# A change to a kernel

A Trainium2 kernel in Tile. Each change is traced through the code before it is run; then its result is given, and at the end why.

## The inputs

From the reference program:

~~~python
kernel_name = 'mk_conv_seq_d2_conv_nchw256_46142e'
def setup_inputs(seed: int = 0):
    np.random.seed(seed)
    _w = jnp.asarray
    def _rec_inputs():
        import jax
        import jax.numpy as jnp
        _gk = jax.random.key(seed)
        x = 7.22e-05 + 1 * jax.random.normal(jax.random.fold_in(_gk, 1), (8, 256, 64, 64), jnp.float32)
        return x
    x = _rec_inputs()
    def _L0_conv_setup():
        import jax, jax.numpy as jnp
        import numpy as np
        B, C, H, W = (8, 256, 64, 64)
        HEADS = 8
        R = 4
        EPS = 1e-06
        key = jax.random.key(seed)
        ks = jax.random.split(key, 6)
        s = lambda k, shape: jax.random.normal(k, shape, jnp.float32) * 0.02
        return {'x': jax.random.normal(ks[0], (B, C, H, W), jnp.float32), 'w_q': s(ks[1], (C, C)), 'w_kv': s(ks[2], (2 * C, C)), 'w_sr': s(ks[3], (C, C, R, R)), 'norm_g': jnp.ones((C,), jnp.float32), 'norm_b': jnp.zeros((C,), jnp.float32), 'w_out': s(ks[4], (C, C)), 'gamma_s': jnp.ones((1,), jnp.float32)}
    _L0_conv_all = _L0_conv_setup()
    _L0_conv_in = {k: v for k, v in _L0_conv_all.items() if k in ('w_q', 'w_kv', 'w_sr', 'norm_g', 'norm_b', 'w_out', 'gamma_s', )}
    del _L0_conv_all
    def _L1_conv_setup():
        import jax, jax.numpy as jnp
        import numpy as np
        DIM = 8
        ATT_EPS = 1e-15
        BN_EPS = 1e-06
        def _relu_linear_att(ms, H, W):
            B = ms.shape[0]
            d = DIM
            qkv = ms.reshape(B, -1, 3 * d, H * W).transpose(0, 1, 3, 2)
            q = jax.nn.relu(qkv[..., :d])
            k = jax.nn.relu(qkv[..., d:2 * d])
            v = qkv[..., 2 * d:]
            v = jnp.pad(v, ((0, 0), (0, 0), (0, 0), (0, 1)), constant_values=1.0)
            kv = jnp.einsum('bhnd,bhne->bhde', k, v)
            out = jnp.einsum('bhnd,bhde->bhne', q, kv)
            out = out[..., :-1] / (out[..., -1:] + ATT_EPS)
            return out.transpose(0, 1, 3, 2).reshape(B, -1, H, W)
        key = jax.random.key(seed)
        ks = jax.random.split(key, 6)
        B, C, H, W = (8, 256, 64, 64)
        td = 256
        return {'x': jax.random.normal(ks[0], (B, C, H, W), jnp.float32), 'w_qkv': jax.random.normal(ks[1], (3 * td, C), jnp.float32) * 0.05, 'w_dw': jax.random.normal(ks[2], (3 * td, 1, 5, 5), jnp.float32) * 0.05, 'w_pw': jax.random.normal(ks[3], (96, 8, 8), jnp.float32) * 0.05, 'w_proj': jax.random.normal(ks[4], (C, 2 * td), jnp.float32) * 0.05, 'bn_gamma': jnp.ones((C,), jnp.float32), 'bn_beta': jnp.zeros((C,), jnp.float32), 'bn_mean': jnp.zeros((C,), jnp.float32), 'bn_var': jnp.ones((C,), jnp.float32)}
    _L1_conv_all = _L1_conv_setup()
    _L1_conv_in = {k: v for k, v in _L1_conv_all.items() if k in ('w_qkv', 'w_dw', 'w_pw', 'w_proj', 'bn_gamma', 'bn_beta', 'bn_mean', 'bn_var', )}
    del _L1_conv_all
    return {
        "x": x,
        "L0_conv_w_q": _L0_conv_in["w_q"],
        "L0_conv_w_kv": _L0_conv_in["w_kv"],
        "L0_conv_w_sr": _L0_conv_in["w_sr"],
        "L0_conv_norm_g": _L0_conv_in["norm_g"],
        "L0_conv_norm_b": _L0_conv_in["norm_b"],
        "L0_conv_w_out": _L0_conv_in["w_out"],
        "L0_conv_gamma_s": _L0_conv_in["gamma_s"],
        "L1_conv_w_qkv": _L1_conv_in["w_qkv"],
        "L1_conv_w_dw": _L1_conv_in["w_dw"],
        "L1_conv_w_pw": _L1_conv_in["w_pw"],
        "L1_conv_w_proj": _L1_conv_in["w_proj"],
        "L1_conv_bn_gamma": _L1_conv_in["bn_gamma"],
        "L1_conv_bn_beta": _L1_conv_in["bn_beta"],
        "L1_conv_bn_mean": _L1_conv_in["bn_mean"],
        "L1_conv_bn_var": _L1_conv_in["bn_var"],
    }
~~~

## The kernel

This version passes the check below. Parts that the changes do not touch are left out, as marked.

~~~python
from contextlib import ExitStack
from types import SimpleNamespace
import concourse.bass as bass
import concourse.tile as tile
from concourse import mybir
from concourse._compat import with_exitstack
from concourse.masks import make_identity
F32 = mybir.dt.float32
AF = mybir.ActivationFunctionType
ALU = mybir.AluOpType
AX = mybir.AxisListType
P = 128
C = 256
HH = WW = 64
HW = HH * WW
R = 4
NB = HH // R
NB2 = 2 * NB
NK = NB * NB
HEADS = 8
D0 = C // HEADS
D1 = 8
NH = P // D1
KS = 5
QB = 512
NG = HW // QB
LN_EPS = 1e-6
BN_EPS = 1e-6
ATT_EPS = 1e-15
E_BUFS = 12
SUM_MAX = 1e17
INVERSE_MAX = 1e25
PW = WW + KS - 1
RS = 16
NS = HH // RS
BR = QB // WW
PE_TAPS = 6
# ... lines 38 to 54 left out
):
    nc = tc.nc
    B = x.shape[0]
    const = ctx.enter_context(tc.tile_pool(name="g_const", bufs=1))
    xpool = ctx.enter_context(tc.tile_pool(name="g_xpool", bufs=2))
    one = ctx.enter_context(tc.tile_pool(name="g_one", bufs=1))
    two = ctx.enter_context(tc.tile_pool(name="g_two", bufs=2))
    psum = ctx.enter_context(tc.tile_pool(name="g_psum", bufs=1, space=bass.MemoryType.PSUM))
    def bank(name):
        return psum.tile([P, 512], F32, tag="mm", name=name, bufs=4)
    def load_x(b):
        xt = xpool.tile([P, 2, HW], F32, tag="x", name=f"x_g")
        src = x[b].rearrange("(c p) n -> p c n", p=P)
        for i in range(4):
            n = HW // 4
            nc.sync.dma_start(xt[:, :, i * n : (i + 1) * n], src[:, :, i * n : (i + 1) * n])
        return xt
    def load(src, name):
        t = const.tile(list(src.shape), F32, tag=name, name=name)
        nc.sync.dma_start(t, src)
        return t
    wsr = const.tile([P, 2, R * R, C], F32, tag="wsr", name="wsr")
# ... lines 77 to 88 left out
    ident = const.tile([P, P], F32, tag="ident", name="ident")
    make_identity(nc, ident)
    mean_w = const.tile([P, P], F32, tag="mean_w", name="mean_w")
    nc.vector.memset(mean_w, 1.0 / C)
    mhalf = const.tile([P, 2], F32, tag="mhalf", name="mhalf")
    nc.vector.memset(mhalf, -0.5)
    wbd = const.tile([P, 6, P], F32, tag="wbd", name="wbd")
# ... lines 96 to 104 left out
    wtap = const.tile([P, 2, PE_TAPS, P], F32, tag="wtap", name="wtap")
# ... lines 106 to 108 left out
    bn = const.tile([P, 3, 2], F32, tag="bn", name="bn")
# ... lines 110 to 115 left out
    def steps(todo):
        for _ in todo:
            pass
    def keys_values(b, xt, kk, vv):
        taps_x = xt.rearrange("p c (i r j s) -> p c i r j s", r=R, s=R, j=WW // R)
        xr = two.tile([P, 2, NK], F32, tag="e", name=f"xr_g", bufs=4)
# ... lines 122 to 143 left out
        sq = two.tile([P, 2, NK], F32, tag="e", name=f"sq_g", bufs=4)
# ... lines 145 to 157 left out
        rstd = two.tile([P, 2, 2], F32, tag="rstd", name=f"rstd_g")
        nc.vector.tensor_scalar_add(rstd[:, 0], var[:, 0:2], LN_EPS)
        nc.gpsimd.tensor_tensor(rstd[:, 1], rstd[:, 0], mhalf, ALU.pow)
        wide = two.tile([P, 2, P], F32, tag="e", name=f"wide_g", bufs=4)
# ... lines 162 to 189 left out
    def layer0(b, xt):
        kk = one.tile([P, 2, NK], F32, tag="kk", name=f"kk_g")
        vv = one.tile([P, 2, C], F32, tag="vv", name=f"vv_g")
        yield from keys_values(b, xt, kk, vv)
        def queries(g, c):
# ... lines 195 to 203 left out
            qs = two.tile([P, QB], F32, tag="q", name=f"q_g_{g}_{c}")
            nc.scalar.mul(qs, ps, D0**-0.5)
            return qs
        def scores(w):
# ... lines 208 to 210 left out
            sc = psum.tile([P, 2, NK], F32, tag="sc", name=f"sc_{u}", bufs=2)
# ... lines 212 to 216 left out
            nmax = two.tile([P, 2], F32, tag="nmax", name=f"nmax_{u}")
            nc.vector.tensor_reduce(nmax, sc, AX.X, ALU.max, negate=True)
            w["e"] = two.tile([P, 2, NK], F32, tag="e", name=f"e_{u}", bufs=4)
# ... lines 220 to 227 left out
        def turned(w):
            u = "_".join(map(str, w["at"]))
            pt = bank(f"et_g_{u}").rearrange("p (k j n) -> p k j n", k=2, j=2)
            for kc in range(2):
                for j in range(2):
                    nc.tensor.transpose(pt[:, kc, j], w["e"][:, j, kc * P : (kc + 1) * P], ident)
            w["et"] = two.tile([P, 2, 2, P], F32, tag="et", name=f"et_g_{u}", bufs=3)
            nc.scalar.copy(w["et"], pt)
        def valued(w):
            g, c, h, bp = w["at"]
            if h == bp == 0:
                w["group"]["av"] = psum.tile([P, 4, 4, D0], F32, tag="av", name=f"av_g_{g}_{c}")
# ... lines 240 to 249 left out
        def normed(w):
            u = f"g_{w['at'][0]}_{w['at'][1]}"
            rsum = two.tile([P, 4, 4], F32, tag="rsum", name=f"rsum_{u}")
            nc.vector.reciprocal(rsum, w["sums"])
            tok = two.tile([P, 4, 4, D0], F32, tag="tok", name=f"tok_{u}", bufs=3)
            nc.vector.tensor_tensor(
                tok, w["group"]["av"], rsum.unsqueeze(3).to_broadcast([P, 4, 4, D0]), ALU.mult
            )
            return tok
        def rows_again(g, c, tok):
            pt = bank(f"a_g_{g}_{c}")
            for blk in range(4):
                nc.tensor.transpose(
                    pt[:, blk * P : (blk + 1) * P], tok[:, blk].rearrange("p h d -> p (h d)"), ident
                )
            a = two.tile([P, QB], F32, tag="att", name=f"att_g_{g}_{c}")
            nc.scalar.copy(a, pt)
            return a
        def added(g, att):
            cols = slice(g * QB, (g + 1) * QB)
            for oc in range(2):
                ps = bank(f"o_g_{g}_{oc}")
                for c in range(2):
                    nc.tensor.matmul(
                        ps, wout[:, c, oc * P : (oc + 1) * P], att[c], start=(c == 0), stop=(c == 1)
                    )
                nc.vector.scalar_tensor_tensor(
                    xt[:, oc, cols], ps, gam[:, 0:1], xt[:, oc, cols], ALU.mult, ALU.add
                )
# ... lines 279 to 281 left out
        for n in range(len(order) + 6):
            if n < len(order):
                g, c, h, bp = order[n]
                if n % per == 0:
                    u = f"g_{g}_{c}"
                    sums = two.tile([P, 4, 4], F32, tag="sums", name=f"sums_{u}")
# ... lines 288 to 306 left out
    def qkv_strip(b, xt, chunk, s, made):
        u = f"g_{chunk}_{s}"
        st = two.tile([P, RS + 4, PW], F32, tag="strip", name=f"strip_{u}", bufs=4)
# ... lines 310 to 334 left out
    def tap_view(st, tap, row, rows):
        dy, dx = tap // KS, tap % KS
        return st[:, row + dy : row + dy + rows, dx : dx + WW]
    def depthwise(st, dw, chunk, which):
        for i, tap in enumerate(which):
            src, w = tap_view(st, tap, 0, RS), wdw[:, chunk, tap : tap + 1]
            if i == 0:
                nc.vector.tensor_scalar_mul(dw, src, w)
            else:
                nc.vector.scalar_tensor_tensor(dw, src, w, dw, ALU.mult, ALU.add)
            yield
    def inside(name, st, func):
        flat = two.tile([P, RS * WW], F32, tag="flat", name=name)
        nc.scalar.activation(
            flat.rearrange("p (r w) -> p r w", w=WW), st[:, 2 : RS + 2, 2 : PW - 2], func
        )
        return flat
    def kv_sums(b, t, s, strips, dws, sums, kvm):
        if s == 0:
            sums[t] = psum.tile([P, 2, C], F32, tag="kv", name=f"kv_g_{t}")
# ... lines 355 to 358 left out
        for i in range(n_tiles):
# ... lines 360 to 370 left out
            kt = two.tile([P, 2, P], F32, tag="kt", name=f"kt_{u}")
            nc.scalar.activation(kt, pt[:, :, 0], AF.Relu)
            vt = two.tile([P, 2, P + 1], F32, tag="vt", name=f"vt_{u}")
# ... lines 374 to 385 left out
        if s == NS - 1:
            for src in range(2):
                m = one.tile([P, P + NH], F32, tag=f"kvm{t}{src}", name=f"kvm_g_{t}_{src}")
# ... lines 389 to 392 left out
    def apply(b, s, xt, strips, dws, kvm):
# ... lines 394 to 411 left out
        for k in range(RS // BR):
            u = f"g_{s}_{k}"
            att = one.tile([P, 4, QB], F32, tag="att1", name=f"att1_{u}")
            tok = None
            for i in range(QB // P + 1):
                last, tok = tok, None
                if i < QB // P:
                    tok = two.tile([P, 2, 2, P], F32, tag="tok", name=f"tok1_{u}_{i}", bufs=3)
                    den = two.tile([P, 2, 2, 2, NH], F32, tag="den", name=f"den_{u}_{i}")
# ... lines 421 to 446 left out
            for oc in range(2):
# ... lines 448 to 452 left out
                y = two.tile([P, QB], F32, tag="y", name=f"y_{u}_{oc}")
# ... lines 454 to 459 left out
    def layer1(b, xt):
        jobs = [(2 * part + t, s, taps) for t in range(2) for s in range(NS) for part in (1, 2)]
        jobs += [(t, s, dve_taps) for s in range(NS) for t in range(2)]
        sums, kvm = {}, {}
        use, pace, ready, pair = iter(()), 1.0, [], []
        steps(qkv_strip(b, xt, *jobs[0][:2], ready))
        for n, (chunk, s, which) in enumerate(jobs):
            st = ready.pop()
            dw = two.tile([P, RS, WW], F32, tag="dw", name=f"dw_g_{chunk}_{s}", bufs=4)
# ... lines 469 to 497 left out
def phase(dy, dx):
    return dy // 2 * 8 + dx // 2 * 4 + dy % 2 * 2 + dx % 2
@with_exitstack
def first_pass(ctx: ExitStack, tc: tile.TileContext, a, fine, planes, x2d, kd, vd, wtd):
    nc = tc.nc
    B = a.x.shape[0]
    const = ctx.enter_context(tc.tile_pool(name="const", bufs=1))
    nilpool = ctx.enter_context(tc.tile_pool(name="nilpool", bufs=1))
    xpools = [[ctx.enter_context(tc.tile_pool(name=f"xpool{i}{j}", bufs=1)) for j in range(2)] for i in range(2)]
    keys = ctx.enter_context(tc.tile_pool(name="keys", bufs=1))
    made = ctx.enter_context(tc.tile_pool(name="made", bufs=1))
    two = ctx.enter_context(tc.tile_pool(name="two", bufs=2))
    rest = ctx.enter_context(tc.tile_pool(name="rest", bufs=2))
    halves = ctx.enter_context(tc.tile_pool(name="halves", bufs=1))
    psum_early = ctx.enter_context(tc.tile_pool(name="psum_early", bufs=1, space=bass.MemoryType.PSUM))
    psum = ctx.enter_context(tc.tile_pool(name="psum", bufs=1, space=bass.MemoryType.PSUM))
    def bank(name):
        return psum.tile([P, 512], F32, tag="mm", name=name, bufs=5)
    def load(src, name):
        consts[name] = (nilpool if name == "wsmall" else const).tile(list(src.shape), F32, tag=name, name=name)
        nc.sync.dma_start(consts[name], src)
    consts, x_tiles = {}, {}
    def new_x(b):
        x_tiles[b] = [
            pool.tile([P, 2, n * QB], F32, tag="x", name=f"x{i}_{b}")
            for i, (pool, n) in enumerate(zip(xpools[b % 2], (6, 2)))
        ]
    def strips(b, s, n=1):
        t, at = (x_tiles[b][0], s) if s < 6 else (x_tiles[b][1], s - 6)
        return t[:, :, at * QB : (at + n) * QB]
    def load_x(b):
        new_x(b)
        for s in range(NG):
            load_strip(b, s)
    def load_strip(b, s):
        src = a.xp[b].rearrange("(c p) n -> p c n", p=P)
        cols = slice(s * QB, (s + 1) * QB)
        nc.sync.dma_start(strips(b, s), src[:, :, cols])
    def load_consts():
        for n, src in (
            ("wq", a.w_q), ("wkv", a.w_kv), ("vec", a.vecs), ("gam", a.gamma_s), ("wout", a.w_out),
            ("wqkv", a.w_qkv), ("wsmall", a.w_small),
        ):
            load(src, n)
        combine_weights()
    combined = halves.tile([P, 3, 4, P], F32, tag="combined", name="combined")
    def combine_weights():
        w = consts["wqkv"].rearrange("p c (j r o) -> p c j r o", j=3, r=2)
        a11, a12, a21, a22 = (w[:, c, :, r] for r in range(2) for c in range(2))
        s1, s2, s3, s4 = (combined[:, :, i] for i in range(4))
        nc.vector.tensor_add(s1, a21, a22)
        nc.vector.tensor_sub(s2, s1, a11)
        nc.vector.tensor_sub(s3, a11, a21)
        nc.vector.tensor_sub(s4, a12, s2)
    ident = const.tile([P, P], F32, tag="ident", name="ident")
    make_identity(nc, ident)
    mean_w = const.tile([P, P], F32, tag="mean_w", name="mean_w")
    nc.vector.memset(mean_w, 1.0 / C)
    ones_w = const.tile([P, D0], F32, tag="ones_w", name="ones_w")
    nc.vector.memset(ones_w, 1.0)
    mhalf = const.tile([P, 2], F32, tag="mhalf", name="mhalf")
    nc.vector.memset(mhalf, -0.5)
    seen = const.tile([P, 4 * B * NG], F32, tag="seen", name="seen")
    nil = nilpool.tile([NB2 + 2, 8 * P], F32, tag="nil", name="nil")
    nc.gpsimd.memset(nil, 0.0)
    def border(b):
        v = vd[b].rearrange("n y x e -> y x n e")
        src = nil.rearrange("p (n e) -> p n e", n=8)
        for i in (0, NB2 + 1):
            tc.keep_in_program_order(nc.sync.dma_start(v[i], src))
            tc.keep_in_program_order(nc.sync.dma_start(v[1 : NB2 + 1, i], src[:NB2]))
    def conv_weights():
        for j in (2, 3, 0, 1):
            wd = made.tile([P, 16, 6, 16], F32, tag="wd", name=f"wd_{j}", bufs=1)
            nc.sync.dma_start(wd[:, :, :4], a.w_big[:, j].rearrange("p g (n f) -> p g n f", n=4))
            tc.keep_in_program_order(nc.vector.tensor_add(wd[:, :, 4:], wd[:, :, 0:4:2], wd[:, :, 1:4:2]))
            for i in range(8):
                w = made.tile([P, 2, 6 * 16, D1], F32, tag="wb", name=f"wb_{j}_{i}", bufs=1)
# ... lines 576 to 587 left out
    def keys_values(b):
        ln = lambda name: keys.tile([P, 2, NK], F32, tag="ln", name=f"{name}_{b}", bufs=3)
        xr = ln("xr")
        ps = psum_early.tile([P, QB], F32, tag="sr", name=f"sr_{b}").rearrange("p (o k) -> p o k", o=2)
        taps = sorted((phase(dy, dx), dy * R + dx) for dy in range(R) for dx in range(R))
        for f, tap in taps:
            w = keys.tile([P, 2, C], F32, tag="wsr", name=f"wsr_{b}_{f}", bufs=4)
# ... lines 595 to 626 left out
        rstd = two.tile([P, 2, 2], F32, tag="rstd", name=f"rstd_{b}")
# ... lines 628 to 641 left out
        kk = two.tile([P, 2, NK], F32, tag="kk", name=f"kk_{b}")
        vv = two.tile([P, 2, C], F32, tag="vv", name=f"vv_{b}")
# ... lines 644 to 660 left out
    def queries(b, s, c):
# ... lines 662 to 670 left out
        qs = two.tile([P, QB], F32, tag="q", name=f"q_{b}_{s}_{c}")
        nc.scalar.copy(qs, ps)
        return qs
    def scores(b, s, c, kc, qs):
# ... lines 675 to 681 left out
        for h in range(4):
            e = two.tile([P, QB], F32, tag="e", name=f"e_{b}_{s}_{c}_{kc}_{h}", bufs=E_BUFS)
# ... lines 684 to 688 left out
    def catch_up():
        was, late[:] = list(late), []
        for f in was:
            f()
    def valued(b, s, c, kc, es):
        if kc == 0:
            sums["av"] = psum_early.tile([P, QB], F32, tag="av", name=f"av_{b}_{s}_{c}")
        for h in range(4):
            cols = slice(h * D0, (h + 1) * D0)
            nc.tensor.matmul(
                sums["av"][cols],
                vvs[b][:, kc, c * P + h * D0 : c * P + (h + 1) * D0],
                es[h],
                start=(kc == 0),
                stop=(kc == 1),
            )
    def joined(es0, es1):
        for h in range(4):
            nc.gpsimd.tensor_tensor(es1[h], es0[h], es1[h], ALU.add)
    def counted(b, s, c, es):
        sums["den"] = psum_early.tile([P, QB], F32, tag="den", name=f"den_{b}_{s}_{c}")
        for h in range(4):
            nc.tensor.matmul(sums["den"][h * D0 : (h + 1) * D0], ones_w, es[h], start=True, stop=True)
    def copied(b, s, c):
        att[b, s, c] = rest.tile([P, QB], F32, tag="att", name=f"att_{b}_{s}_{c}", bufs=4)
        nc.scalar.copy(att[b, s, c], sums["av"])
    def normed(b, s, c):
        den = sums["den"]
        i = 2 * ((b * NG + s) * 2 + c)
        turn = rest.tile([P, NB, D0], F32, tag="rden", name=f"rden_{b}_{s}_{c}", bufs=1)
        one = two.tile([P, NB], F32, tag="one", name=f"one_{b}_{s}_{c}")
        tc.keep_in_program_order(nc.vector.transpose(turn.rearrange("p n d -> p (n d)"), den))
        nc.vector.reciprocal(one, turn[:, :, 0])
        r = rest.tile([P, NB, D0], F32, tag="rall", name=f"rall_{b}_{s}_{c}", bufs=1)
# ... lines 723 to 725 left out
        def noted():
            for k, t in enumerate((turn[:, :, 0], one)):
                copy = two.tile([P, NB], F32, tag="copy", name=f"copy_{b}_{s}_{c}_{k}")
                tc.keep_in_program_order(
                    nc.scalar.activation(copy, t, AF.Copy, accum_out=seen[:, i + k : i + k + 1])
                )
        late.append(noted)
    def added(b, s, att, oc):
        xt, cols = strips(b, s), slice(s * QB, (s + 1) * QB)
        ps = bank(f"o_{b}_{s}_{oc}")
        for c in range(2):
            nc.tensor.matmul(ps, consts["wout"][:, c, oc * P : (oc + 1) * P], att[c], start=(c == 0), stop=(c == 1))
        nc.vector.scalar_tensor_tensor(
            xt[:, oc], ps, consts["gam"][:, 0:1], xt[:, oc], ALU.mult, ALU.add
        )
        nc.sync.dma_start(x2d[b][oc * P : (oc + 1) * P, cols], xt[:, oc])
    quarters = {}
    def differences(b, g):
        x = strips(b, 2 * g, 2).rearrange("p c (h n) -> p c h n", h=2)
        b11, b12, b21, b22 = (x[:, c, h] for c in range(2) for h in range(2))
        t = halves.tile([P, 4, QB], F32, tag="differences", name=f"differences_{b}_{g}", bufs=1)
        t1, t2, t3, t4 = (t[:, i] for i in range(4))
        nc.vector.tensor_sub(t1, b12, b11)
        nc.vector.tensor_sub(t2, b22, t1)
        nc.gpsimd.tensor_tensor(t3, b22, b12, ALU.subtract)
        nc.vector.tensor_sub(t4, t2, b21)
        quarters[b, g] = b11, b21, b22, t1, t2, t3, t4
    def new_stage(b, g, j):
        st = rest.tile([P, 4, NB + 1, NB + 1], F32, tag=f"stage{j % 2}", name=f"stage_{b}_{g}_{j}", bufs=1)
        nc.gpsimd.memset(st[:, :, 0 if g // 2 else NB], 0.0)
        nc.gpsimd.memset(st[:, :, :, 0 if g % 2 else NB], 0.0)
        return st
    def qkv(b, g, pair):
# ... lines 759 to 765 left out
        if pair:
            turned = [
                rest.tile([P, NB // 2, 4, D0], F32, tag=f"turned{j}", name=f"turned_{b}_{g}_{j}", bufs=1) for j in js
            ]
        def product(i, w, x):
            ps = bank(f"qkv_{name}_{i}")
            nc.tensor.matmul(ps, w, x, start=True, stop=True)
            return ps
        def part(i):
            return halves.tile([P, QB], F32, tag=f"part{i}", name=f"part_{name}_{i}", bufs=1)
        def ended(r, h, u, ps, op=ALU.add):
# ... lines 777 to 783 left out
            whole = halves.tile([P, QB], F32, tag="whole", name=f"whole_{name}_{r}_{h}", bufs=6)
            nc.vector.tensor_tensor(whole, u, ps, op)
            def turn():
                tc.keep_in_program_order(
                    nc.vector.transpose(
                        turned[r][:, :, 2 * h : 2 * h + 2].rearrange("p y f e -> p f y e"),
                        whole.rearrange("p (f y e) -> p f y e", f=2, y=NB // 2),
                    )
                )
                if stages:
                    tc.keep_in_program_order(nc.scalar.copy(inside, rows(whole)))
# ... lines 795 to 814 left out
        def ready(r):
            if turned:
                late.append(lambda: stored(r))
            else:
                stored(r)
        u = {}
        def p1():
            ps = product(1, w[:, 0, 0], b11)
            u[1] = part(1)
            nc.scalar.copy(u[1], ps)
        def p2():
            ended(0, 0, u[1], product(2, w[:, 1, 0], b21))
        def p6():
            u[2] = part(2)
            nc.vector.tensor_add(u[2], u[1], product(6, s2, t2))
        def p7():
            u[3] = part(3)
            nc.vector.tensor_add(u[3], u[2], product(7, s3, t3))
        def p4():
            ended(1, 0, u[3], product(4, w[:, 1, 1], t4), ALU.subtract)
        def p5():
            ps = product(5, s1, t1)
            ended(1, 1, u[3], ps)
            u[4] = part(4)
            nc.vector.tensor_add(u[4], u[2], ps)
            ready(1)
        def p3():
            ended(0, 1, u[4], product(3, s4, b22))
            ready(0)
# ... lines 844 to 862 left out
    def qkv_lazy(b, g, pair):
        made = []
        def go(i):
            def run():
                if i == 0:
                    made.extend(qkv(b, g, pair))
                made[i]()
            return run
        return [go(i) for i in range(7)]
# ... lines 872 to 927 left out
    both = halves.tile([P, 2], F32, tag="both", name="both")
# ... lines 929 to 931 left out
    fits = halves.tile([P, 4], F32, tag="fits", name="fits")
# ... lines 933 to 937 left out
def second_pass(ctx: ExitStack, tc: tile.TileContext, a, planes, kd, vd, wtd, kvd, attd):
    nc = tc.nc
    B = a.x.shape[0]
    def pool(name, bufs=1):
        return ctx.enter_context(tc.tile_pool(name=name, bufs=bufs))
    late, const = pool("late2", 2), pool("const2")
    first, second, small, mid, odd, w_taps, pairs, sides, between, third, third_w, w_q, two, more = (
        pool("first2"), pool("second2"), pool("small2", 2), pool("mid2"), pool("odd2"), pool("taps2"),
        pool("pairs2", 2), pool("sides2", 2), pool("between2", 2), pool("third2"), pool("third_w2"), pool("wq2"),
        pool("two2", 2), pool("more2"),
    )
    psums = {
        tag: ctx.enter_context(tc.tile_pool(name=f"psum_{tag}", bufs=1, space=bass.MemoryType.PSUM))
        for tag in ("cv", "raw", "sums", "few", "ng")
    }
    def bank(tag, name, bufs=1, n=512):
        return psums[tag].tile([P, n], F32, tag=tag, name=name, bufs=bufs)
# ... lines 955 to 957 left out
    def load_weights(u, what, g):
        t, k, b = units[u]
        if g == 0:
            home = (second if k % 2 else first) if what else (third_w if k % 2 else w_q)
            wt[t, k, what] = home.tile([P, 4, 6 * P], F32, tag=f"w{what}_{k % 2}", name=f"w{what}_{t}_{k}")
        nc.sync.dma_start(wt[t, k, what][:, g], wtd[2 * what + t][:, 4 * k + g])
    def load_cells(u, what):
        t, k, b = units[u]
        home = (odd if u % 2 else first) if what else (more if u % 2 else third)
        d = home.tile([P, 4, (NB + 1) ** 2], F32, tag=f"d{what}_{u % 2}", name=f"d{what}_{u}")
        nc.sync.dma_start(d, planes[b, 2 * what + t][4 * k : 4 * k + 4].rearrange("g p e -> p g e"))
        grids[u, what] = d.rearrange("p g (y x) -> p g y x", x=NB + 1)
    def load_tokens(u):
        t, k, b = units[u]
        kq = (odd if u % 2 else first).tile([P, 2, 4, P], F32, tag=f"kq_{u % 2}", name=f"kq_{u}")
# ... lines 973 to 977 left out
        vq = (first, odd, second)[u % 3].tile([P, 4, 6 * P], F32, tag=f"vq_{u % 3}", name=f"vq_{u}")
# ... lines 979 to 984 left out
    def paired(u, what):
        d = grids[u, what]
        c = (pairs if what else late).tile([P, 2 + what, 4, (NB + 1) * NB // 2], F32, tag=f"c{what}", name=f"c{what}_{u}")
        v = c.rearrange("p n g (y x) -> p n g y x", x=NB // 2)
        d0, d1, d2 = (d[:, :, :, i : i + NB - 1 : 2] for i in range(3))
        nc.vector.tensor_sub(v[:, 0], d0, d1)
        nc.vector.tensor_sub(v[:, 1], d2, d1)
        if what:
            nc.gpsimd.tensor_copy(v[:, 2], d1)
        cells[u, what] = c
# ... lines 995 to 1000 left out
    def load(home, src, name):
        t = home.tile(list(src.shape), F32, tag=name, name=name)
        nc.sync.dma_start(t, src)
        return t
    taps = []
    def load_taps(t):
        taps.append((more if t else w_taps).tile([P, 4, 36, D1], F32, tag="taps", name=f"taps_{t}"))
        nc.sync.dma_start(taps[t], a.w_taps[:, 4 * t : 4 * t + 4])
# ... lines 1009 to 1014 left out
    ones = const.tile([P, 1], F32, tag="ones", name="ones")
    nc.vector.memset(ones, 1.0)
    eps = late.tile([P, 1], F32, tag="eps", name="eps", bufs=1)
    nc.vector.memset(eps, ATT_EPS)
    kts, reds, raws, mraws, state, few, qs, bds, done = {}, {}, {}, {}, {}, {}, {}, {}, {}
    def reduced(u, what, t):
        r = mid.tile([P, 4, P], F32, tag=f"red_{what}", name=f"red_{what}_{u}", bufs=1)
        nc.gpsimd.tensor_tensor(r, t[0], t[1], ALU.add)
        nc.gpsimd.tensor_tensor(r[:, :2], r[:, :2], r[:, 2:], ALU.add)
        nc.gpsimd.tensor_tensor(r[:, 0], r[:, 0], r[:, 1], ALU.add)
        reds[u, what] = r[:, 0]
    def positive(u):
        kq = kqs[u]
        tc.keep_in_program_order(nc.scalar.activation(kq, kq, AF.Relu))
        reduced(u, "raw", (kq[:, 0], kq[:, 1]))
    def convolve(u, what, i):
# ... lines 1031 to 1033 left out
        for g in range(4):
            for da in range(2):
# ... lines 1036 to 1040 left out
                if what:
                    nc.tensor.matmul(out, x, m, start=(da == 0), stop=(da == 1))
                else:
                    if i == 2:
                        out = out.rearrange("p (y x) -> p y x", y=NB)
                    nc.tensor.matmul(out, m, x, start=(da == 0), stop=(da == 1))
        if i == 2:
            both = (between if what else late).tile([P, QB], F32, tag="both", name=f"both{what}_{u}")
            nc.scalar.copy(both, ps)
            home = (second if u % 2 else sides) if what else two
            r = home.tile([P, 2, 4, P], F32, tag=f"r{what}", name=f"r{what}_{u}", bufs=2 - what)
            state[u, what] = (r, both)
            (kts if what else qs)[u] = r
        else:
            r, both = state[u, what]
            s = sides.tile([P, QB], F32, tag="s", name=f"s{what}_{u}_{i}")
            nc.vector.tensor_add(s, ps, both)
            nc.scalar.activation(r[:, i].rearrange("p h n -> p (h n)"), s, AF.Relu)
    def summed_raw(u):
        kq, vq = kqs.pop(u), vqs[u]
        ps = bank("raw", f"raw_{u}")
        for i in range(8):
# ... lines 1063 to 1072 left out
    def summed(u):
        kt, vq = kts.pop(u), vqs.pop(u)
        kt = kt.rearrange("p q h (n e) -> p q h n e", n=4)
        ps = bank("sums", f"sums_{u}")
# ... lines 1077 to 1086 left out
        t, k, b = units[u]
        reduced(u, "agg", (kt[:, 0].rearrange("p h n e -> p n h e"), kt[:, 1].rearrange("p h n e -> p n h e")))
        p = small.tile([P, 36, D1], F32, tag="p", name=f"p_{u}", bufs=1)
        nc.vector.tensor_mul(p, ps[:, : 36 * D1].rearrange("p (n e) -> p n e", e=D1), taps[t][:, k])
        s = small.tile([P, 2, D1], F32, tag="kv", name=f"kv_{u}")
        nc.vector.tensor_reduce(s[:, 0], p.rearrange("p n e -> p e n"), AX.X, ALU.add)
        x = small.tile([P, D1, D1], F32, tag="mixed", name=f"mixed_{u}")
        nc.vector.tensor_mul(x, mix[:, 4 * t + k], s[:, 0].unsqueeze(1).to_broadcast([P, D1, D1]))
        nc.vector.tensor_reduce(s[:, 1], x, AX.X, ALU.add)
        m = small.tile([P, D0 + 4], F32, tag="m", name=f"m_{u}")
# ... lines 1097 to 1103 left out
    def ended_raw(u):
        t, k, b = units[u]
        ps = raws.pop(u)
        col = ps[:, 64:65]
        nc.tensor.matmul(col, reds.pop((u, "raw")), ones, start=True, stop=True)
        m = small.tile([P, D0 + 1], F32, tag="mraw", name=f"mraw_{u}")
        nc.vector.tensor_copy(m[:, :D0], ps[:, :D0])
        nc.vector.tensor_copy(m[:, D0:], col)
        mraws[u] = m
    def stored_raw(u):
        t, k, b = units[u]
        tc.keep_in_program_order(nc.sync.dma_start(kvd[b, t][:, k], mraws.pop(u)))
    def ended(u):
        few[u] = bank("few", f"few_{u}")
        col, m = few[u][:, :1], state[u, "m"]
        nc.tensor.matmul(col, reds.pop((u, "agg")), ones, start=True, stop=True)
        nc.vector.tensor_scalar_mul(m[:, D0:], msk, col)
    def spread(u):
        ps = few.pop(u)[:, 64 : 64 + D0 + 4]
        nc.tensor.matmul(ps, rep_w, state.pop((u, "m")), start=True, stop=True)
        r = small.tile([P, D0 + 4], F32, tag="rep", name=f"rep_{u}")
        nc.scalar.copy(r, ps)
        bd = two.tile([P, 4, P + 16], F32, tag="bd", name=f"bd_{u}", bufs=3)
        nc.gpsimd.tensor_tensor(
            bd[:, :, :P].rearrange("p h (f e) -> p h f e", e=D1),
            r[:, :D0].rearrange("p (h e) -> p h e", e=D1).unsqueeze(2).to_broadcast([P, 4, 16, D1]),
            pix.unsqueeze(1).unsqueeze(3).to_broadcast([P, 4, 16, D1]),
            ALU.mult,
        )
        nc.gpsimd.tensor_tensor(
            bd[:, :, P:],
            r[:, D0:].unsqueeze(2).to_broadcast([P, 4, 16]),
# ... lines 1136 to 1139 left out
    def applied(u, par):
# ... lines 1141 to 1145 left out
        den = late.tile([P, 2, 4, 16], F32, tag="den", name=f"den_{u}_{par}")
        nc.scalar.activation(den[:, 0], pn[:, :, P : P + 16], AF.Identity, bias=eps)
        nc.vector.reciprocal(den[:, 1], den[:, 0])
        tok = late.tile([P, 16, D0], F32, tag="tok", name=f"tok_{u}_{par}")
        nc.vector.tensor_tensor(
            tok.rearrange("p f (h e) -> p h f e", e=D1),
            pn[:, :, :P].rearrange("p h (f e) -> p h f e", e=D1),
            den[:, 1].unsqueeze(3).to_broadcast([P, 4, 16, D1]),
            ALU.mult,
        )
        if par == 0:
            done[u] = two.tile([P, 16, D0, 2], F32, tag="att", name=f"att_{u}")
        nc.vector.transpose(done[u][:, :, :, par], tok)
    def stored(u):
        t, k, b = units[u]
        c0 = P * t + D0 * k
        src = done.pop(u).rearrange("p f e q -> p (f e q)")
        put = nc.sync.dma_start(attd[b][c0 : c0 + D0].rearrange("c j n -> j c n"), src)
        if u < n_all - 3:
            tc.keep_in_program_order(put)
    positive(0)
    paired(0, 1)
    for u in range(n_all + 3):
        p, q, r = u - 1, u - 2, u - 3
        now, was, conv, out = u < n_all, 0 <= p < n_all, 0 <= q < n_all, 0 <= r < n_all
        if 0 < u < n_all:
            summed_raw(u)
        if 1 < u < n_all - 1:
            load_tokens(u + 1)
        if 0 < p < n_all:
            load_cells(p, 0)
        if was:
            stored_raw(p)
        if r > 0:
            stored(r - 1)
        if was:
            summed(p)
        if now:
            convolve(u, 1, 2)
        if out:
            applied(r, 0)
        if u + 1 < n_all:
            paired(u + 1, 1)
        if now:
            convolve(u, 1, 0)
            if u == 0:
# ... lines 1192 to 1196 left out
        if u == 0:
# ... lines 1198 to 1200 left out
            load_taps(1)
        if was:
            ended(p)
        if conv:
# ... lines 1205 to 1210 left out
        if u + 1 < n_all:
            positive(u + 1)
        if was:
            spread(p)
        if conv:
            convolve(q, 0, 1)
        if now and u + B < n_all:
            b = units[u][2]
            load_weights(u + B - b, 1 if b < 4 else 0, b % 4)
    stored(n_all - 1)
@with_exitstack
def third_pass(ctx: ExitStack, tc: tile.TileContext, a, planes, x2d, kvd, attd, out):
    nc = tc.nc
    B = a.x.shape[0]
    late = ctx.enter_context(tc.tile_pool(name="late3", bufs=2))
    data, flattened = (ctx.enter_context(tc.tile_pool(name=name, bufs=2)) for name in ("data3", "flattened3"))
    const = ctx.enter_context(tc.tile_pool(name="const3", bufs=1))
    results = ctx.enter_context(tc.tile_pool(name="results3", bufs=2))
    psums = {
        tag: ctx.enter_context(tc.tile_pool(name=f"psum_{tag}", bufs=2, space=bass.MemoryType.PSUM))
        for tag in ("p", "n", "at")
    }
    halves = ctx.enter_context(tc.tile_pool(name="halves3", bufs=2))
    steps = [(b, half, cls) for b in range(B) for half in range(2) for cls in range(4)]
    n_all = len(steps)
    kvms, aggs, raws, xss, flats, atts, ys, sides = {}, {}, {}, {}, {}, {}, {}, {}
    msk = data.tile([P, P], F32, tag="msk", name="msk", bufs=1)
    nc.sync.dma_start(msk, a.mask)
    def load_sums(b):
        kvp = data.tile([P, 2, 4, D0 + 1], F32, tag="kvp", name=f"kvp_{b}")
# ... lines 1241 to 1243 left out
        kva = data.tile([P, 2, D0 + 1], F32, tag="kva", name=f"kva_{b}")
        nc.vector.tensor_add(kva, kvp[:, :, 0], kvp[:, :, 1])
        m = data.tile([P, 2, P + NH], F32, tag="kvm", name=f"kvm_{b}")
# ... lines 1247 to 1255 left out
    def loads(n):
# ... lines 1257 to 1259 left out
        raw = data.tile([P, 2, 4, 8 * (NB + 1)], F32, tag="raw", name=f"raw_{n}", bufs=3)
# ... lines 1261 to 1269 left out
        xs = data.tile([P, 2, 4, P], F32, tag="xs", name=f"xs_{n}", bufs=5)
        for c in range(2):
            nc.sync.dma_start(
                xs[:, c],
                x2d[b][c * P : (c + 1) * P].rearrange("p (k f h n) -> p k f h n", k=4, f=4, h=2)[
                    :, cls, :, half
                ],
            )
        xss[n] = xs
        if cls == 0:
            g = data.tile([P, 2, 2, 1024], F32, tag="agg", name=f"agg_{n}")
# ... lines 1281 to 1286 left out
    def flat(n, t):
        b, half, cls = steps[n]
        if t == 0:
            flats[n] = flattened.tile([P, 2, 4, P], F32, tag="q", name=f"q_{n}")
        col = cls % 2
        src = raws[n].rearrange("p t f (y x) -> p t f y x", x=NB + 1)
        for f in range(0, 4, 2):
            step = nc.scalar.activation(
                flats[n][:, t, f : f + 2].rearrange("p f (y x) -> p f y x", y=8),
                src[:, t, f : f + 2, :, col : col + NB],
                AF.Relu,
            )
            if n > 0:
                tc.keep_in_program_order(step)
            yield
    loads(0)
    vec = const.tile([P, 6, 2], F32, tag="vec", name="vec")
    nc.sync.dma_start(vec, a.vecs)
    wproj = const.tile([P, 4, C], F32, tag="wproj", name="wproj")
    nc.sync.dma_start(wproj, a.w_proj)
    loads(1)
    ident = const.tile([P, P], F32, tag="ident", name="ident")
    make_identity(nc, ident)
    mhalf = const.tile([P, 2], F32, tag="mhalf", name="mhalf")
    nc.vector.memset(mhalf, -0.5)
    eps = const.tile([P, 1], F32, tag="eps", name="eps")
    nc.vector.memset(eps, ATT_EPS)
    bn = const.tile([P, 3, 2], F32, tag="bn", name="bn")
    inv, shift = bn[:, 0], bn[:, 1]
    nc.vector.tensor_scalar_add(bn[:, 2], vec[:, 5], BN_EPS)
    nc.gpsimd.tensor_tensor(inv, bn[:, 2], mhalf, ALU.pow)
    nc.vector.tensor_mul(inv, inv, vec[:, 2])
    nc.vector.tensor_mul(shift, vec[:, 4], inv)
    nc.vector.tensor_sub(shift, vec[:, 3], shift)
    ones = const.tile([P, P], F32, tag="ones", name="ones")
    nc.vector.memset(ones, 1.0)
    scales = psums["at"].tile([P, 512], F32, tag="at", name="scales")
    diag = const.tile([P, 2, P], F32, tag="diag", name="diag")
# ... lines 1325 to 1327 left out
    wide = const.tile([P, C], F32, tag="wide", name="wide")
# ... lines 1329 to 1331 left out
    combined = const.tile([P, 5, 2, P], F32, tag="combined", name="combined")
# ... lines 1333 to 1338 left out
    def applied(n, i):
        b, half, cls = steps[n]
        q, kvm = flats[n], kvms[b]
        pn = psums["n"].tile([P, 1024], F32, tag="n", name=f"n_{n}_{i}").rearrange("p (j n) -> p j n", j=4)
        for j in range(4):
            f, t = 2 * i + j // 2, j % 2
            step = nc.tensor.matmul(pn[:, j, : P + NH], q[:, t, f], kvm[:, t], start=True, stop=True)
            tc.keep_in_program_order(step)
        den = data.tile([P, 2, 4, NH], F32, tag="den", name=f"den_{n}_{i}")
        tc.keep_in_program_order(nc.scalar.activation(den[:, 0], pn[:, :, P : P + NH], AF.Identity, bias=eps))
        nc.vector.reciprocal(den[:, 1], den[:, 0])
        tok = late.tile([P, 4, P], F32, tag="tok", name=f"tok_{n}_{i}", bufs=3)
        nc.vector.tensor_tensor(
            tok.rearrange("p j (h e) -> p j h e", e=D1),
            pn[:, :, :P].rearrange("p j (h e) -> p j h e", e=D1),
            den[:, 1].unsqueeze(3).to_broadcast([P, 4, NH, D1]),
            ALU.mult,
        )
        return tok
    def turned(n, i, tok):
        if i == 0:
            atts[n] = late.tile([P, 2, 2, 2 * P], F32, tag="att", name=f"att_{n}", bufs=3)
        pa = psums["at"].tile([P, 512], F32, tag="at", name=f"at_{n}_{i}")
        for j in range(4):
            out = pa.rearrange("p (t j f n) -> p t j f n", t=2, j=2, f=2)[:, j % 2, :, j // 2]
            nc.tensor.transpose(out, tok[:, j], ident)
        nc.scalar.copy(atts[n][:, i].rearrange("p t n -> p (t n)"), pa)
    def agg(n, i):
        b, half, cls = steps[n]
        f = 4 * cls + 2 * i
        return aggs[b, half][:, :, :, f : f + 2].rearrange("p t j f n -> p t j (f n)")
    def early_side(n):
        sides[n] = halves.tile([P, 4, 2, 2, P], F32, tag="sides", name=f"sides_{n}")
        nc.vector.tensor_sub(sides[n][:, 0], agg(n, 1), agg(n, 0))
    def late_sides(n):
        t1, t2, t3, t4 = (sides[n][:, i] for i in range(4))
        raw0, raw1 = (atts[n][:, i].rearrange("p t (j n) -> p t j n", j=2) for i in range(2))
        nc.gpsimd.tensor_tensor(t2, raw1, t1, ALU.subtract)
        nc.gpsimd.tensor_tensor(t3, raw1, agg(n, 1), ALU.subtract)
        nc.gpsimd.tensor_tensor(t4, t2, raw0, ALU.subtract)
    banks, outs, parts = {}, {}, {}
    def product(n, place, w, x, first=False):
        for t in range(2):
            step = nc.tensor.matmul(
                place.rearrange("p (j n) -> p j n", j=2),
                w[:, t],
                x[:, t],
                start=first and t == 0,
                stop=t == 1,
                skip_group_check=True,
            )
            tc.keep_in_program_order(step)
    def quarter(n, oc, i):
        return outs[n][:, oc, i].rearrange("p f (j n) -> p j f n", j=2)
    def split(t):
        return t.rearrange("p (j f n) -> p j f n", j=2, f=2)
    def first_products(n):
        xy, zb = (psums["p"].tile([P, 512], F32, tag=f"p{i}", name=f"p{i}_{n}", bufs=1) for i in range(2))
        banks[n] = x, y, z = xy[:, :C], xy[:, C:], zb[:, :C]
        outs[n] = halves.tile([P, 2, 2, 2, P], F32, tag="z", name=f"z_{n}")
        parts[n] = halves.tile([P, 3, C], F32, tag="parts", name=f"parts_{n}")
        product(n, x, a11, agg(n, 0), first=True)
        nc.scalar.activation(parts[n][:, 0], x, AF.Identity, bias=shift[:, 0:1])
        product(n, y, a12, atts[n][:, 0].rearrange("p t (j n) -> p t j n", j=2))
        nc.vector.tensor_add(quarter(n, 0, 0), split(parts[n][:, 0]), split(y))
    def second_products(n):
        x, y, z = banks[n]
        product(n, x, s2, sides[n][:, 1])
        nc.scalar.activation(parts[n][:, 1], x, AF.Identity, bias=shift[:, 0:1])
        product(n, z, s1, sides[n][:, 0], first=True)
        nc.scalar.activation(parts[n][:, 2], z, AF.Identity, bias=shift[:, 1:2])
        product(n, x, s3, sides[n][:, 2])
        nc.vector.tensor_add(quarter(n, 1, 1), split(parts[n][:, 2]), split(x))
    def last_products(n):
        x, y, z = banks.pop(n)
        product(n, x, minus, sides[n][:, 3])
        tc.keep_in_program_order(
            nc.scalar.activation(quarter(n, 1, 0), split(x), AF.Identity, bias=shift[:, 1:2])
        )
        product(n, z, s4, atts.pop(n)[:, 1].rearrange("p t (j n) -> p t j n", j=2))
        nc.vector.tensor_add(quarter(n, 0, 1), split(parts.pop(n)[:, 1]), split(z))
        sides.pop(n)
    def finished(n, oc, i):
        b, half, cls = steps[n]
        if cls == oc == i == 0:
            ys[b, half] = results.tile([P, 2, HW // 2], F32, tag="y", name=f"y_{b}_{half}")
        y = ys[b, half]
        yv = y.rearrange("p c (y a i x b j) -> p c a b i j y x", y=8, a=2, i=2, x=NB, b=2, j=2)
        (nc.vector if i else nc.gpsimd).tensor_tensor(
            yv[:, oc, cls // 2, cls % 2, i],
            outs[n][:, oc, i].rearrange("p f (y x) -> p f y x", x=NB),
            xss[n][:, oc, 2 * i : 2 * i + 2].rearrange("p f (y x) -> p f y x", x=NB),
            ALU.add,
        )
        if cls == 3 and i == 1:
            cols = slice(half * (HW // 2), (half + 1) * (HW // 2))
            ready.append((out[b].rearrange("(c p) n -> p c n", p=P)[:, oc, cols], y[:, oc]))
    def some(pieces):
        return next(pieces, None)
# ... lines 1438 to 1441 left out
    for n in range(n_all + 3):
        m = n - 2
        now, was, then = n < n_all, 0 <= n - 1 < n_all, 0 <= m < n_all
        if n + 2 < n_all:
            loads(n + 2)
            for dst, src in ready:
                tc.keep_in_program_order(nc.sync.dma_start(dst, src))
            ready = []
        pieces = (x for t in range(2) for x in flat(n + 1, t)) if n + 1 < n_all else iter(())
        if then:
            first_products(m)
            finished(m, 0, 0)
        if m > 0:
            finished(m - 1, 0, 1)
        if now:
            early_side(n)
        if was:
            for i in range(2):
                turned(n - 1, i, toks.pop((n - 1, i)))
            late_sides(n - 1)
        if then:
# ... lines 1463 to 1465 left out
        some(pieces)
        if now:
            toks[n, 0] = applied(n, 0)
            some(pieces)
# ... lines 1470 to 1477 left out
def kernel_body(ctx: ExitStack, tc: tile.TileContext, a, out):
    nc = tc.nc
    B = a.x.shape[0]
    flag = ctx.enter_context(tc.tile_pool(name="flag", bufs=1))
    fine = flag.tile([P, 1], mybir.dt.int32, tag="fine", name="fine")
    dram = ctx.enter_context(tc.tile_pool(name="dram", bufs=1, space=bass.MemoryType.DRAM))
    def scratch(name, shape):
        return dram.tile(shape, F32, tag=name, name=name)
# ... lines 1486 to 1501 left out
def _conv(np, w_dw):
    w = np.zeros((4, D1, 4, 6, NH, 4, R * R), np.float32)
    w_dw = w_dw.reshape(6, NH, D1, KS, KS)
    def place(big, small, d):
        return 4 * d + (small if big else 2 + small)
    for k in range(4):
        for f in range(4):
# ... lines 1509 to 1516 left out
def _taps(np, w_dw):
    w = np.zeros((4, 4, D1, 8, 3, 3, 4, D1), np.float32)
    w_dw = w_dw.reshape(8, 4, D1, KS, KS)
    for f in range(4):
        for y in range(6):
            for x in range(6):
                ty, tx = y - f // 2, x - f % 2
                if 0 <= ty < KS and 0 <= tx < KS:
                    w[:, f, :, :, y // 2, x // 2, y % 2 * 2 + x % 2] = w_dw[:, :, :, ty, tx].transpose(1, 0, 2)[:, None]
    return w.reshape(P, 8, 36, D1)
def _layout(np, a):
    def rows(m):
        m = m.reshape((m.shape[0] // P, P) + m.shape[1:])
        return np.ascontiguousarray(np.swapaxes(m, 0, 1))
    def by_part(m):
        m = m.reshape((C // D1, 3, D1) + m.shape[1:])
        return np.swapaxes(m, 0, 1).reshape((3 * C,) + m.shape[3:])
# ... lines 1534 to 1546 left out
    return {
# ... lines 1548 to 1565 left out
        "replicate": np.tile(np.eye(D1, dtype=np.float32), (NH, R * R)),
        "pixel": np.kron(np.eye(R * R, dtype=np.float32), np.ones((D1, 1), np.float32)),
    }
def build(arrays, out_shape):
    import concourse.bacc as _bacc
    nc = _bacc.Bacc("TRN2", target_bir_lowering=False, num_devices=1, dynamic_dma_scratch_size=1024)
    args = {
        n: nc.dram_tensor(f"in_{n}_dram", a.shape, mybir.dt.from_np(a.dtype), kind="ExternalInput").ap()
        for n, a in arrays.items()
    }
    out = nc.dram_tensor("out_0_dram", out_shape, F32, kind="ExternalOutput").ap()
    with tile.TileContext(nc) as tc:
        kernel_body(tc, SimpleNamespace(**args), out)
    return nc
def kernel(**inputs):
    import numpy as np
    from concourse.bass_utils import run_bass_kernel_spmd
    arrays = _layout(np, {n: np.asarray(v) for n, v in inputs.items()})
    nc = build(arrays, arrays["x"].shape)
    r = run_bass_kernel_spmd(nc, [{f"in_{n}_dram": a for n, a in arrays.items()}], core_ids=[0])
    return r.results[0]["out_0_dram"].reshape(inputs["x"].shape)
~~~

## The check

Each version is built for the chip and then run in the instruction-level simulator with its race detector on. The run must end, and the outputs must be finite and agree with the reference within bounds. A version can fail by a data race, a semaphore race, a deadlock, NaN or inf, wrong values, a read of memory that it has not written, or a refusal by the build. The simulator fills memory that was never written with NaN and refuses most reads of bytes that still belong to an earlier tile. Tile gives a tile its slot at its first write; tiles of one tag take their slots in the order in which the code first writes them, while other ready work may be reordered; a deadlock over slots is found when the kernel is built.

## Change 1, to the kernel above

~~~diff
--- before.py
+++ after.py
@@ -1267,7 +1267,7 @@
                 ],
             )
         raws[n] = raw
-        xs = data.tile([P, 2, 4, P], F32, tag="xs", name=f"xs_{n}", bufs=5)
+        xs = data.tile([P, 2, 4, P], F32, tag="xs", name=f"xs_{n}", bufs=6)
         for c in range(2):
             nc.sync.dma_start(
                 xs[:, c],
@@ -1346,14 +1346,15 @@
             tc.keep_in_program_order(step)
         den = data.tile([P, 2, 4, NH], F32, tag="den", name=f"den_{n}_{i}")
         tc.keep_in_program_order(nc.scalar.activation(den[:, 0], pn[:, :, P : P + NH], AF.Identity, bias=eps))
-        nc.vector.reciprocal(den[:, 1], den[:, 0])
+        tc.keep_in_program_order(nc.vector.reciprocal(den[:, 1], den[:, 0]))
         tok = late.tile([P, 4, P], F32, tag="tok", name=f"tok_{n}_{i}", bufs=3)
-        nc.vector.tensor_tensor(
+        scaled = nc.vector.tensor_tensor(
             tok.rearrange("p j (h e) -> p j h e", e=D1),
             pn[:, :, :P].rearrange("p j (h e) -> p j h e", e=D1),
             den[:, 1].unsqueeze(3).to_broadcast([P, 4, NH, D1]),
             ALU.mult,
         )
+        tc.keep_in_program_order(scaled)
         return tok
     def turned(n, i, tok):
         if i == 0:
@@ -1369,7 +1370,7 @@
         return aggs[b, half][:, :, :, f : f + 2].rearrange("p t j f n -> p t j (f n)")
     def early_side(n):
         sides[n] = halves.tile([P, 4, 2, 2, P], F32, tag="sides", name=f"sides_{n}")
-        nc.vector.tensor_sub(sides[n][:, 0], agg(n, 1), agg(n, 0))
+        tc.keep_in_program_order(nc.vector.tensor_sub(sides[n][:, 0], agg(n, 1), agg(n, 0)))
     def late_sides(n):
         t1, t2, t3, t4 = (sides[n][:, i] for i in range(4))
         raw0, raw1 = (atts[n][:, i].rearrange("p t (j n) -> p t j n", j=2) for i in range(2))
@@ -1400,7 +1401,7 @@
         product(n, x, a11, agg(n, 0), first=True)
         nc.scalar.activation(parts[n][:, 0], x, AF.Identity, bias=shift[:, 0:1])
         product(n, y, a12, atts[n][:, 0].rearrange("p t (j n) -> p t j n", j=2))
-        nc.vector.tensor_add(quarter(n, 0, 0), split(parts[n][:, 0]), split(y))
+        tc.keep_in_program_order(nc.vector.tensor_add(quarter(n, 0, 0), split(parts[n][:, 0]), split(y)))
     def second_products(n):
         x, y, z = banks[n]
         product(n, x, s2, sides[n][:, 1])
@@ -1408,7 +1409,7 @@
         product(n, z, s1, sides[n][:, 0], first=True)
         nc.scalar.activation(parts[n][:, 2], z, AF.Identity, bias=shift[:, 1:2])
         product(n, x, s3, sides[n][:, 2])
-        nc.vector.tensor_add(quarter(n, 1, 1), split(parts[n][:, 2]), split(x))
+        tc.keep_in_program_order(nc.vector.tensor_add(quarter(n, 1, 1), split(parts[n][:, 2]), split(x)))
     def last_products(n):
         x, y, z = banks.pop(n)
         product(n, x, minus, sides[n][:, 3])
@@ -1416,7 +1417,7 @@
             nc.scalar.activation(quarter(n, 1, 0), split(x), AF.Identity, bias=shift[:, 1:2])
         )
         product(n, z, s4, atts.pop(n)[:, 1].rearrange("p t (j n) -> p t j n", j=2))
-        nc.vector.tensor_add(quarter(n, 0, 1), split(parts.pop(n)[:, 1]), split(z))
+        tc.keep_in_program_order(nc.vector.tensor_add(quarter(n, 0, 1), split(parts.pop(n)[:, 1]), split(z)))
         sides.pop(n)
     def finished(n, oc, i):
         b, half, cls = steps[n]
@@ -1424,12 +1425,14 @@
             ys[b, half] = results.tile([P, 2, HW // 2], F32, tag="y", name=f"y_{b}_{half}")
         y = ys[b, half]
         yv = y.rearrange("p c (y a i x b j) -> p c a b i j y x", y=8, a=2, i=2, x=NB, b=2, j=2)
-        (nc.vector if i else nc.gpsimd).tensor_tensor(
+        step = (nc.vector if i else nc.gpsimd).tensor_tensor(
             yv[:, oc, cls // 2, cls % 2, i],
             outs[n][:, oc, i].rearrange("p f (y x) -> p f y x", x=NB),
             xss[n][:, oc, 2 * i : 2 * i + 2].rearrange("p f (y x) -> p f y x", x=NB),
             ALU.add,
         )
+        if i == 1:
+            tc.keep_in_program_order(step)
         if cls == 3 and i == 1:
             cols = slice(half * (HW // 2), (half + 1) * (HW // 2))
             ready.append((out[b].rearrange("(c p) n -> p c n", p=P)[:, oc, cols], y[:, oc]))
@@ -1451,10 +1454,10 @@
         if then:
             first_products(m)
             finished(m, 0, 0)
+        if was:
+            early_side(n - 1)
         if m > 0:
             finished(m - 1, 0, 1)
-        if now:
-            early_side(n)
         if was:
             for i in range(2):
                 turned(n - 1, i, toks.pop((n - 1, i)))
~~~

### Trace

1. The diff, hunk by hunk, all of it in `third_pass`:
   - `xs` goes from `bufs=5` to `bufs=6` (pool `data3`, tag `xs`).
   - In `applied`, the reciprocal on `den` and the multiply into `tok` are wrapped in `keep_in_program_order`.
   - In `early_side`, the subtract into `sides[n][:, 0]` is wrapped.
   - In `first_products`, the add into `quarter(n, 0, 0)` is wrapped. It reads PSUM `y`, half of bank `p0`.
   - In `second_products` and `last_products`, the adds into quarters (1,1) and (0,1) are wrapped. They read `x` in `p0` and `z` in `p1`.
   - In `finished`, the vector form (`i == 1`) is wrapped; the gpsimd form is not.
   - In the main loop, `early_side(n)` under `if now` becomes `early_side(n - 1)` under `if was`, placed after `finished(m, 0, 0)` and before `finished(m - 1, 0, 1)`.

2. Space for the sixth `xs` slot. One tile is 2*4*128*4 = 4096 B per partition. The printed tags of the pass are:
   - `late3`: 3*2048 + 3*4096 = 18432.
   - `data3`: 512 + 2112 + 576 + 2304 + 13056 + 24576 + 32768 + 1024 = 76928.
   - `flattened3`: 8192.
   - `const3`: about 12448.
   - `results3`: 2*16384 = 32768.
   - `halves3`: 16384 + 8192 + 6144 = 30720.

   The sum is about 179.5 KB. The Trainium skill's SBUF page gives 224 KiB active and about 208 KiB usable, or 212992 B. The margin is over 30 KB, and `loads` and `load_sums` are partly left out. Nothing here points to a space failure.

3. Does every `sides` tile still have its `t1` before use?
   - n = 0: `was` is false, so nothing is written; neither is `late_sides` called.
   - n = 1: `early_side(0)` creates `sides[0]` and writes slice 0. Later in the same trip, `late_sides(0)` reads `t1` and writes t2 to t4.
   - n = 2: `early_side(1)` and `late_sides(1)` run. Products of step 0 read `sides[0]`, which was completed in the trip before.
   - n = n_all: `was` is still true because n - 1 = n_all - 1, so the last tile is made.
   - n = n_all + 1: `was` is false, and only steps n_all - 1 and older are processed.

   Both producers of one tile are under the same condition, so no slice is read unwritten and no key is missing.

4. Are the `agg` bytes still the right ones when the read comes one trip later? Tag `agg` has two slots, one tile per half, that is per four steps. At trip n, `loads(n + 2)` with class 0 replaces the tile of steps n-6 to n-3. The latest reader among those is step n-3: `early_side(n-3)` and `late_sides(n-3)` at trip n-2, and `first_products(n-3)` at trip n-1. All are traced before the load. The dictionary key also lives long enough, because `first_products(m)` with m = n-2 reads `agg(m, 0)` after the new `agg(n - 1, ...)` would be read for that same step. Tile tracks the reads and holds the slot.

5. Could the pinned `early_side` wait for a slot that only a later pinned instruction frees? Tag `sides` has two slots. In the old placement, trip n would write `sides[n]`, needing `sides[n-2]` = `sides[m]`, whose products come later in that same trip. Pinned there, the subtract would stand ahead of vector adds in `second_products(m)` and `last_products(m)`. In the new placement, trip n writes `sides[n-1]`, needing `sides[n-3]`. Its last reader is `product(n, x, minus, sides[n][:, 3])` in `last_products(n-3)`. The call line is left out, but its result, quarter (0,1), is consumed by `finished(m - 1, 0, 1)` at trip n, so `last_products(n-3)` must be traced before this point. No printed call stands between the start of trip n and `early_side`, except `first_products` and `finished(m, 0, 0)`, and the first reuses the same one-slot `p0` and `p1`, so the call belongs to trip n-1. The wait points backwards.

6. The same question for `xs`. At trip n, `loads(n + 2)` writes `xs[n+2]`. With five slots it needs `xs[n-3]`, read by `finished(n-3, 0, 1)`, which comes later in trip n and is now pinned. Output DMAs on the same sync queue are pinned after the load. With six slots it needs `xs[n-4]`, whose printed last use is `finished(n-4, 0, 1)` at trip n-1. For n = 4, `xs[6]` takes the slot of `xs[0]`, read at trip 3. The load depends only on work traced earlier.

7. Other slots in front of pinned vector work:
   - `den`, two slots: (n,i) needs (n-1,i), whose readers (reciprocal, multiply) are in the trip before.
   - `tok`, three slots: (n,0) needs (n-2,1), transposed at trip n-1; (n,1) needs (n-1,0), transposed by `turned` earlier in trip n.
   - `z`, two slots: `outs[m]` needs `outs[m-2]`, whose printed last reader `finished(m-2, 0, 1)` is at trip m+1, before `first_products(m)` at trip m+2.
   - `parts`, two slots: `parts[m]` needs `parts[m-2]`, last read in `last_products(m-2)` two trips earlier.
   - `y`, two slots: a new half needs the half from eight steps earlier, whose output DMAs are flushed from `ready` within a trip or so of its last class.
   - `n` in PSUM, two slots of two banks: pn(n,i) needs pn(n-1,i), read by the denominator activation and the multiply of the same call.

   Each wait points to earlier text. Thus program order itself is likely a feasible order, and the pins close no cycle through these slots with the printed lines.

8. Do the banks and accumulations change? In `first_products`, `product(n, x, a11, ..., first=True)` clears the written bits of all of `p0`, and `y` is then written without start, so its first matmul overwrites and its second adds. The pinned add reads `y` in `p0`, and the next matmul, `product(n, x, s2, ...)`, writes the same bank. The PSUM page of the Trainium skill warns that a collision of two engines in one bank and quadrant is an error; Tile orders same-bank accesses of two engines within a tensor, and a pin removes none of those edges. The matmul order was already pinned in `product`, so the sums have the same order.

9. Operands and names. No operand, dtype or engine changes: reciprocal, multiply, subtract and adds stay on the vector engine, with at most one PSUM input each, as in `split(parts[n][:, 0]), split(y)`. In `finished`, the gpsimd branch reads only SBUF. Local `step` and `scaled` shadow nothing used elsewhere in those functions; `steps` is a different name. Wrapping the return of a vector `tensor_add` is already used in `conv_weights`. The return of `reciprocal` and `tensor_sub` is not printed, but they are calls of the same family.

10. The unpinned vector instructions (`kva` in `load_sums`, partly left out) feed `kvm` for `applied`. They depend on DMAs and on sums from two batches back, so pinned work waiting on them does not wait on itself. The gpsimd `late_sides` reads `t1`, produced by a pinned subtract traced just before, which closes too.

11. Weighing. No value path changes; only order, one call's trip and a slot count do. The riskiest new access is the pinned write of `sides[n - 1]` into a two-slot tag. It is closed by `last_products(n-3)` in the preceding trip, and for `xs` by `bufs=6`. Remaining doubt lies in the left-out calls of trips and in the helper itself. The forecast is a pass.

Verdict before the run: it passes the check (chance of passing: 88 in 100).

### Result

The version passed the check.

## Why change 1 passed

A near version deadlocked:

~~~text
DeadlockException: Deadlock detected!
Tile sides_2_29582 (needed by I-29583, InstTensorTensor from kernel.py::1373) is waiting for a slot of tag 'sides' of pool 'halves3' (bufs=2); all of that tag's slots are held by sides_0_29485, sides_1_29518.
Tile raw_6_29720 (needed by I-29721, InstDMACopy from kernel.py::1263) is waiting for a slot of tag 'raw' of pool 'data3' (bufs=3); all of that tag's slots are held by raw_3_29512, raw_4_29561, raw_5_29642.
Tile xs_6_29723 (needed by I-29724, InstDMACopy from kernel.py::1272) is waiting for a slot of tag 'xs' of pool 'data3' (bufs=6); all of that tag's slots are held by xs_0_29426, xs_1_29439, xs_2_29482, xs_3_29515, xs_4_29564, xs_5_29645.
[cut]
~~~

From that version to this one:

~~~diff
--- before.py
+++ after.py
@@ -1455,8 +1455,8 @@
             first_products(m)
             finished(m, 0, 0)
+        if was:
+            early_side(n - 1)
         if m > 0:
             finished(m - 1, 0, 1)
-        if now:
-            early_side(n)
         if was:
             for i in range(2):
~~~

The risky place is the pinned subtract in `early_side`, because tag `sides` has two slots.

In the near version `early_side(n)` at trip 2 writes `sides[2]`, which needs the slot of `sides[0]`. The products of step 0 release that slot, and they come later in trip 2. `product(n, x, minus, sides[n][:, 3])` accumulates onto `x`, so it must wait until the add into `quarter(n, 1, 1)` has read `x`. That add is itself pinned, behind the waiting subtract. The cycle is closed.

The message agrees: `sides_2_29582`, needed by I-29583, waits while `sides_0_29485` and `sides_1_29518` hold the slots. The `raw_6` and `xs_6` waits are likely consequences. The add as the other member is likely, since the message is cut.

With `early_side(n - 1)` under `if was`, trip n needs the slot of `sides[n-3]`. Its quarter (0,1) is consumed by `finished(m - 1, 0, 1)` in the same trip, so its products belong to earlier text. `late_sides(n - 1)` still follows its `t1`.

The kernel before change 1 also had `early_side(n)` there, but its subtract and adds were not pinned and could be reordered.

The deciding rule comes from code and message: a pinned instruction must not wait for a slot freed only behind it. The pass settles nothing about the chip.

The trace in hindsight. The forecast was right. Step 5 decided it: it predicted that the old placement, pinned, would put the subtract "ahead of vector adds in `second_products(m)` and `last_products(m)`", which the near run bears out.

Step 5 has one false remark: "No printed call stands between the start of trip n and `early_side`, except `first_products` and `finished(m, 0, 0)`". `loads(n + 2)` and the output `dma_start` calls also stand there; the conclusion survives. The space total recounts to 179488 B.

Step 5 inferred the left-out call of `last_products`. Step 10's "sums from two batches back" rested on the partly left-out `load_sums`. The pass settles both doubts for the build and simulator.

To carry over. When instructions of one engine are pinned to program order, check for each pinned write to a slotted tag that the last use (read or write) of the slot it reuses, and everything that use waits for, stands earlier in the text.
